# A change to a kernel

A Trainium2 kernel in Tile for eight cores. Each change is traced through the code before it is run; then its result is given, and at the end why.

## The inputs

From the reference program:

~~~python
kernel_name = 'mk_prb_d1_jaxref_r4_aecf13'
~~~

The reference program's inputs, by name, type and shape, before any split over the cores:

~~~text
L0_attn_x: bfloat16 [8, 512, 256]
L0_attn_Wq: bfloat16 [256, 1024]
L0_attn_Wk: bfloat16 [256, 256]
L0_attn_Wv: bfloat16 [256, 256]
L0_attn_Wo: bfloat16 [1024, 256]
L0_ffn_Wq: bfloat16 [256, 256]
L0_ffn_bq: bfloat16 [256]
L0_ffn_Wk: bfloat16 [256, 256]
L0_ffn_bk: bfloat16 [256]
L0_ffn_Wv: bfloat16 [256, 256]
L0_ffn_bv: bfloat16 [256]
L0_ffn_Wo: bfloat16 [256, 256]
L0_ffn_bo: bfloat16 [256]
L0_ffn_router_w: bfloat16 [256, 1]
L0_ffn_router_b: bfloat16 [1]
L0_ffn_W1: bfloat16 [4, 256, 1024]
L0_ffn_b1: bfloat16 [4, 1024]
L0_ffn_W2: bfloat16 [4, 1024, 256]
L0_ffn_b2: bfloat16 [4, 256]
L0_ffn_ln1_g: bfloat16 [256]
L0_ffn_ln1_b: bfloat16 [256]
L0_ffn_ln2_g: bfloat16 [256]
L0_ffn_ln2_b: bfloat16 [256]
~~~

## The kernel

This version passes the check below.

~~~python
import math
import numpy as np
import ml_dtypes
from concourse import mybir
import concourse.tile as tile
from concourse.libnrt import PhysicalAddress, get_dma_mask_from_physical, logical_to_physical_core_id
BF = mybir.dt.bfloat16
F32 = mybir.dt.float32
A = mybir.AluOpType
AF = mybir.ActivationFunctionType
X = mybir.AxisListType.X
L, D, H, KV, HD, FF, E = 512, 256, 16, 4, 64, 1024, 4
P = 128
MAGIC = 12582912.0
def input_shard_spec():
    return {"L0_attn_x": (("core_a", "core_b", "hbm"), None, None)}
def _rope_tables():
    inv = (1.0 / 10000.0 ** (np.arange(0, HD, 2, dtype=np.float32) / HD)).astype(np.float32)
    fr = np.arange(L, dtype=np.float32)[:, None] * inv[None, :]
    c = np.cos(fr).T
    s = np.sin(fr).T
    t = np.stack([np.tile(c, (4, 1)), np.tile(s, (4, 1))], axis=1)
    return t.astype(ml_dtypes.bfloat16)
def _alibi_table():
    start = 2.0 ** (-2.0 ** (-(math.log2(H) - 3)))
    slopes = np.array([start * start ** i for i in range(H)])
    k = np.arange(L, dtype=np.float64)
    w = np.exp(slopes[None, :] * (k[:, None] - (L - 1)))
    return w.reshape(4, P, H).transpose(1, 0, 2).astype(np.float32).copy()
def kernel(tc, ins, outs):
    nc = tc.nc
    out = outs[0]
    nc_allow = nc.allow_non_contiguous_dma(reason="small bias loads")
    nc_allow.__enter__()
    lp = nc.allow_low_precision(reason="bf16 activations")
    lp.__enter__()
    rope_d = nc.inline_tensor(_rope_tables(), name="rope_tab")
    alibi_d = nc.inline_tensor(_alibi_table(), name="alibi_tab")
    ident_d = nc.inline_tensor(np.eye(P).astype(ml_dtypes.bfloat16), name="ident_tab")
    with tc.sbuf_pool(name="const", bufs=1) as cp, tc.sbuf_pool(name="work", bufs=1) as wp, \
            tc.sbuf_pool(name="rot", bufs=2) as rp, tc.sbuf_pool(name="small", bufs=4) as sp, \
            tc.psum_pool(name="ps_s", bufs=3) as ps_s, tc.psum_pool(name="ps_mm", bufs=2) as ps_mm:
        ps_pv = ps_mm
        xs = cp.tile([P, 4, D], BF, name="xs")
        xv = ins["L0_attn_x"][0].rearrange("(t p) d -> p t d", p=P)
        ident = cp.tile([P, P], BF, name="ident")
        wpq = cp.tile([P, 2, H, 32], BF, name="wpq")
        wpk = cp.tile([P, 2, H, 32], BF, name="wpk")
        bq = cp.tile([P, 4], BF, name="bq")
        bk = cp.tile([P, 4], BF, name="bk")
        bqf = cp.tile([P, 4], F32, name="bqf")
        bkf = cp.tile([P, 4], F32, name="bkf")
        dum = cp.tile([P, 1], F32, name="dum")
        nc.vector.memset(dum[:], 1.0)
        nc.vector.memset(bq[:], 0.0)
        nc.vector.memset(bk[:], 0.0)
        nc.vector.memset(wpq[:], 0.0)
        nc.vector.memset(wpk[:], 0.0)
        def load_w(name, n, eng):
            src = ins[name]
            t = cp.tile([P, src.shape[0] // P, n], BF, name="w_" + name)
            eng.dma_start(t[:], src[:, :].rearrange("(c p) n -> p c n", p=P))
            return t
        def bcast(name):
            t = cp.tile([P, D], BF, name="bc_" + name)
            nc.sync.dma_start(t[:], ins[name].rearrange("(o d) -> o d", o=1).broadcast_to([P, D]))
            return t
        nc.sync.dma_start(xs[:, 0, :], xv[:, 0, :])
        nc.scalar.dma_start(xs[:, 1, :], xv[:, 1, :])
        nc.sync.dma_start(xs[:, 2, :], xv[:, 2, :])
        nc.scalar.dma_start(xs[:, 3, :], xv[:, 3, :])
        fwq = load_w("L0_ffn_Wq", D, nc.sync)
        fwk = load_w("L0_ffn_Wk", D, nc.scalar)
        nc.gpsimd.dma_start(ident[:], ident_d[:, :])
        nc.scalar.activation(dum[:], dum[:], AF.Sqrt)
        for (dst, nm) in ((bq, "L0_ffn_bq"), (bk, "L0_ffn_bk")):
            for j in range(4):
                nc.sync.dma_start(dst[32 * j:32 * j + 16, :], ins[nm].rearrange("(t j i) -> j i t", j=4, i=16)[j])
        fwv = load_w("L0_ffn_Wv", D, nc.sync)
        bvb = bcast("L0_ffn_bv")
        awk = load_w("L0_attn_Wk", KV * HD, nc.sync)
        awq = load_w("L0_attn_Wq", H * HD, nc.sync)
        rope = cp.tile([P, 2, L], BF, name="rope")
        nc.sync.dma_start(rope[:], rope_d[:, :, :])
        awv = load_w("L0_attn_Wv", KV * HD, nc.sync)
        alibi = cp.tile([P, 4, H], F32, name="alibi")
        nc.sync.dma_start(alibi[:], alibi_d[:, :, :])
        bob = bcast("L0_ffn_bo")
        fwo = load_w("L0_ffn_Wo", D, nc.sync)
        g1 = bcast("L0_ffn_ln1_g")
        b1l = bcast("L0_ffn_ln1_b")
        rwb = cp.tile([P, D], BF, name="rwb")
        nc.sync.dma_start(rwb[:], ins["L0_ffn_router_w"].rearrange("d o -> o d").broadcast_to([P, D]))
        rbb = cp.tile([P, 1], BF, name="rbb")
        nc.sync.dma_start(rbb[:], ins["L0_ffn_router_b"].rearrange("(o d) -> o d", o=1).broadcast_to([P, 1]))
        w1 = cp.tile([P, E, 2, FF], BF, name="w1")
        w2 = cp.tile([P, E, 8, D], BF, name="w2")
        for e in range(E):
            nc.sync.dma_start(w1[:, e], ins["L0_ffn_W1"][e].rearrange("(c p) n -> p c n", p=P))
            nc.sync.dma_start(w2[:, e], ins["L0_ffn_W2"][e].rearrange("(c p) n -> p c n", p=P))
        b1T = cp.tile([P, E * 8], BF, name="b1T")
        nc.sync.dma_start(b1T[:], ins["L0_ffn_b1"].rearrange("e (f p) -> p (e f)", p=P))
        b2b = cp.tile([P, E, D], BF, name="b2b")
        nc.sync.dma_start(b2b[:], ins["L0_ffn_b2"].rearrange("(o e) d -> o e d", o=1).broadcast_to([P, E, D]))
        awo = load_w("L0_attn_Wo", D, nc.sync)
        g2 = bcast("L0_ffn_ln2_g")
        b2l = bcast("L0_ffn_ln2_b")
        def ln_stats(src_of, rstd_eng, name):
            mv = sp.tile([P, 4, 2], F32, name="mv", tag="mv")
            for t in range(4):
                st = sp.tile([P, 6], F32, name="st", tag="st")
                nc.vector.bn_stats(st[:], src_of(t))
                nc.vector.bn_aggr(mv[:, t, :], st[:])
            rstd = sp.tile([P, 4], F32, name="rstd", tag="rstd")
            if rstd_eng == "act":
                nc.vector.tensor_scalar(rstd[:], mv[:, :, 1], 1e-5, None, op0=A.add)
                nc.scalar.activation(rstd[:], rstd[:], AF.Sqrt)
                nc.vector.reciprocal(rstd[:], rstd[:])
            else:
                ve = sp.tile([P, 4], F32, name="ve", tag="ve")
                nc.gpsimd.tensor_scalar(ve[:], mv[:, :, 1], 1e-5, None, op0=A.add)
                nc.gpsimd.tensor_tensor(rstd[:], ve[:], mhalf[:], op=A.pow)
            return mv, rstd
        mhalf = cp.tile([P, 4], F32, name="mhalf")
        nc.gpsimd.memset(mhalf[:], -0.5)
        def transpose_to(dst, src_of, n_src, n_blk, engs):
            for b in range(n_blk):
                pt = ps_mm.tile([P, 4 * P], BF, name="pt", tag="mm")
                for t in range(n_src):
                    nc.tensor.transpose(pt[:, t * P:(t + 1) * P], src_of(t, b), ident[:])
                engs[b % len(engs)](dst[:, b, :], pt[:, :])
        act_copy = lambda o, i: nc.scalar.copy(o, i)
        dve_copy = lambda o, i: nc.vector.tensor_copy(o, i)
        mv, rstd = ln_stats(lambda t: xs[:, t, :], "act", "ln0")
        xn = cp.tile([P, 4, D], F32, name="xn")
        xnb = cp.tile([P, 4, D], BF, name="xnb")
        for t in range(4):
            nc.vector.tensor_scalar(xnb[:, t, :], xs[:, t, :], mv[:, t, 0:1], rstd[:, t:t + 1], op0=A.subtract, op1=A.mult)
        xnT = cp.tile([P, 2, L], BF, name="xnT")
        transpose_to(xnT, lambda t, b: xnb[:, t, b * P:(b + 1) * P], 4, 2, [act_copy, dve_copy])
        nc.scalar.activation(dum[:], dum[:], AF.Exp)
        fq = cp.tile([P, 4, L], BF, name="fq")
        fk = cp.tile([P, 4, L], BF, name="fk")
        def pad_cols(w, c, t):
            if t < 3:
                return w[:, c, t * 64:t * 64 + 80]
            return w[:, c, t * 64:t * 64 + 64]
        def proj_ffn_qk(w, bias, dst, t, eng):
            pm = ps_mm.tile([P, L], F32, name="pm", tag="mm")
            wp_ = wpad[w]
            for c in range(2):
                nc.tensor.matmul(pm[:], wp_[:, c, t * P:(t + 1) * P], xnT[:, c, :], start=(c == 0), stop=(c == 1))
            nc.vector.tensor_scalar(dst[:, t, :], pm[:], bias[:, t:t + 1], None, op0=A.add)
        wpad = {}
        nc.gpsimd.tensor_copy(bqf[:], bq[:])
        nc.gpsimd.tensor_copy(bkf[:], bk[:])
        for nm, w, wt in (("q", fwq, wpq), ("k", fwk, wpk)):
            for c in range(2):
                nc.gpsimd.tensor_copy(wt[:, c, :, 0:16], w[:, c, :].rearrange("p (h i) -> p h i", i=16))
            wpad[nm] = wt[:].rearrange("p c h i -> p c (h i)")
        for t in range(4):
            proj_ffn_qk("q", bqf, fq, t, None)
            proj_ffn_qk("k", bkf, fk, t, None)
        vf = cp.tile([P, 4, H, 17], BF, name="vf")
        nc.gpsimd.memset(vf[:, :, :, 16:17], 1.0)
        for t in range(4):
            pm = ps_mm.tile([P, L], F32, name="pm", tag="mm")
            for c in range(2):
                nc.tensor.matmul(pm[:, 0:D], xnT[:, c, t * P:(t + 1) * P], fwv[:, c, :], start=(c == 0), stop=(c == 1))
            nc.vector.tensor_tensor(vf[:, t, :, 0:16], pm[:, 0:D].rearrange("p (h i) -> p h i", i=16),
                                    bvb[:].rearrange("p (h i) -> p h i", i=16), op=A.add)
        for t in range(4):
            nc.gpsimd.tensor_scalar(xn[:, t, :], xs[:, t, :], mv[:, t, 0:1], rstd[:, t:t + 1], op0=A.subtract, op1=A.mult)
        def scores_exp(pt, kt, mms, scale):
            ss = [ps_s.tile([P, 2, L], F32, name="s", tag="s") for _ in range(2)]
            lists = [mms(j, kt) for j in range(4)]
            n = len(lists[0])
            for i in range(n):
                for j in range(4):
                    l_, r_ = lists[j][i]
                    nc.tensor.matmul(ss[j // 2][:, j % 2, :], l_, r_, start=(i == 0), stop=(i == n - 1))
            for half in range(2):
                nc.scalar.activation(pt[:, 2 * half:2 * half + 2, kt, :], ss[half][:], AF.Exp, scale=scale)
        fa = cp.tile([P, 4, D], BF, name="fa")
        def ffn_pv(pt, t):
            pv = ps_pv.tile([P, 4, 4, 17], F32, name="pvf", tag="mm")
            for j in range(4):
                for qt in range(4):
                    for kt in range(4):
                        nc.tensor.matmul(pv[:, j, qt, :], pt[:, j, kt, qt * P:(qt + 1) * P], vf[:, kt, 4 * t + j, :],
                                         start=(kt == 0), stop=(kt == 3))
            rec = sp.tile([P, 4, 4], F32, name="recf", tag="recf")
            nc.vector.reciprocal(rec[:], pv[:, :, :, 16])
            for qt in range(4):
                nc.vector.tensor_tensor(fa[:, qt, t * 64:(t + 1) * 64].rearrange("p (j i) -> p j i", i=16),
                                        pv[:, :, qt, 0:16],
                                        rec[:, :, qt:qt + 1].broadcast_to([P, 4, 16]), op=A.mult)
        for t in range(4):
            pt = rp.tile([P, 4, 4, L], BF, name="pt_f", tag="ptile")
            def mms(j, kt, t=t):
                return [(fk[32 * j:32 * j + 16, t, kt * P:(kt + 1) * P], fq[32 * j:32 * j + 16, t, :])]
            for kt in range(4):
                scores_exp(pt, kt, mms, 0.25)
            ffn_pv(pt, t)
        q1 = cp.tile([P, 5, 2, L], BF, name="q1")
        def proj_rope(w_of, dst):
            pms = []
            for half in range(2):
                pm = ps_mm.tile([P, L], F32, name="pm", tag="mm")
                for c in range(2):
                    nc.tensor.matmul(pm[:], w_of(c, half), xnT[:, c, :], start=(c == 0), stop=(c == 1))
                pms.append(pm)
            tmps = []
            for half in range(2):
                for cs in range(2):
                    tm = rp.tile([P, L], BF, name="rt%d%d" % (half, cs))
                    nc.vector.tensor_tensor(tm[:], pms[half][:], rope[:, cs, :], op=A.mult)
                    tmps.append(tm)
            nc.vector.tensor_tensor(dst[:, 0, :], tmps[0][:], tmps[3][:], op=A.subtract)
            nc.vector.tensor_tensor(dst[:, 1, :], tmps[2][:], tmps[1][:], op=A.add)
        awkr = cp.tile([P, 2, 2, KV, 32], BF, name="awkr")
        awqr = cp.tile([P, 2, 4, 2, KV, 32], BF, name="awqr")
        for c in range(2):
            for s in range(2):
                nc.gpsimd.tensor_copy(awkr[:, c, s], awk[:, c, :].rearrange("p (g s f) -> p s g f", g=4, s=2)[:, s])
                nc.gpsimd.tensor_copy(awqr[:, c, :, s], awq[:, c, :].rearrange("p (g t s f) -> p s t g f", g=4, t=4, s=2)[:, s])
        proj_rope(lambda c, half: awkr[:, c, half].rearrange("p g f -> p (g f)"), q1[:, 4])
        for t in range(4):
            proj_rope(lambda c, half: awqr[:, c, t, half].rearrange("p g f -> p (g f)"), q1[:, t])
        vw = cp.tile([P, 4, H, 66], BF, name="vw")
        nc.gpsimd.memset(vw[:, :, :, 65:66], 1.0)
        nc.gpsimd.tensor_copy(vw[:, :, :, 64], alibi[:])
        va = cp.tile([P, 4, KV * HD], BF, name="va")
        for t in range(4):
            pm = ps_mm.tile([P, L], F32, name="pm", tag="mm")
            for c in range(2):
                nc.tensor.matmul(pm[:, 0:D], xnT[:, c, t * P:(t + 1) * P], awv[:, c, :], start=(c == 0), stop=(c == 1))
            nc.vector.tensor_copy(va[:, t, :], pm[:, 0:D])
            for g in range(4):
                nc.gpsimd.tensor_tensor(vw[:, t, 4 * g:4 * g + 4, 0:64],
                                        va[:, t, g * 64:(g + 1) * 64].rearrange("p (o d) -> p o d", o=1).broadcast_to([P, 4, 64]),
                                        alibi[:, t, 4 * g:4 * g + 4].rearrange("p (g o) -> p g o", o=1).broadcast_to([P, 4, 64]),
                                        op=A.mult)
        aa = cp.tile([P, 4, H * HD], BF, name="aa")
        def attn_pv(pt, t, g):
            h = 4 * g + t
            pv = ps_pv.tile([P, 4, 66], F32, name="pva", tag="mm")
            for qt in range(4):
                for kt in range(4):
                    nc.tensor.matmul(pv[:, qt, :], pt[:, g, kt, qt * P:(qt + 1) * P], vw[:, kt, h, :],
                                     start=(kt == 0), stop=(kt == 3))
            rec = sp.tile([P, 4], F32, name="reca", tag="reca")
            nc.vector.reciprocal(rec[:], pv[:, :, 64])
            nc.vector.tensor_tensor(aa[:, :, h * 64:(h + 1) * 64], pv[:, :, 0:64],
                                    rec[:].rearrange("p (q o) -> p q o", o=1).broadcast_to([P, 4, 64]), op=A.mult)
        r1 = cp.tile([P, 4, D], F32, name="r1")
        x1b = cp.tile([P, 4, D], BF, name="x1b")
        x1T = cp.tile([P, 2, L], BF, name="x1T")
        onehot = cp.tile([P, 4, E], F32, name="onehot")
        acc = cp.tile([P, 4, D], F32, name="acc")
        def ffn_post():
            for t in range(4):
                nc.gpsimd.tensor_tensor(xn[:, t, :], xn[:, t, :], bob[:], op=A.add)
            faT = cp.tile([P, 2, L], BF, name="faT")
            transpose_to(faT, lambda t, b: fa[:, t, b * P:(b + 1) * P], 4, 2, [dve_copy])
            for t in range(4):
                pm = ps_mm.tile([P, L], F32, name="pm", tag="mm")
                for c in range(2):
                    nc.tensor.matmul(pm[:, 0:D], faT[:, c, t * P:(t + 1) * P], fwo[:, c, :], start=(c == 0), stop=(c == 1))
                nc.vector.tensor_tensor(r1[:, t, :], pm[:, 0:D], xn[:, t, :], op=A.add)
            mv1, rstd1 = ln_stats(lambda t: r1[:, t, :], "pool", "ln1")
            for t in range(4):
                nc.vector.tensor_scalar(r1[:, t, :], r1[:, t, :], mv1[:, t, 0:1], rstd1[:, t:t + 1], op0=A.subtract, op1=A.mult)
                nc.vector.tensor_tensor(r1[:, t, :], r1[:, t, :], g1[:], op=A.mult)
                nc.vector.tensor_tensor(r1[:, t, :], r1[:, t, :], b1l[:], op=A.add)
                nc.vector.tensor_copy(x1b[:, t, :], r1[:, t, :])
            transpose_to(x1T, lambda t, b: x1b[:, t, b * P:(b + 1) * P], 4, 2, [dve_copy])
            keys = sp.tile([P, 4], F32, name="keys")
            for t in range(4):
                scr = sp.tile([P, D], F32, name="scr", tag="scr")
                nc.vector.scalar_tensor_tensor(scr[:], r1[:, t, :], 1.0, rwb[:], op0=A.mult, op1=A.mult, accum_out=keys[:, t:t + 1])
            rbf = sp.tile([P, 1], F32, name="rbf")
            nc.vector.tensor_copy(rbf[:], rbb[:])
            nc.vector.tensor_scalar(keys[:], keys[:], rbf[:, 0:1], None, op0=A.add)
            def floor_(src, nm):
                r = sp.tile([P, 4], F32, name="fl" + nm)
                gt = sp.tile([P, 4], F32, name="gt" + nm)
                nc.vector.tensor_scalar(r[:], src[:], MAGIC, MAGIC, op0=A.add, op1=A.subtract)
                nc.vector.tensor_tensor(gt[:], r[:], src[:], op=A.is_gt)
                nc.vector.tensor_tensor(r[:], r[:], gt[:], op=A.subtract)
                return r
            fl = floor_(keys, "a")
            q4 = sp.tile([P, 4], F32, name="q4")
            nc.vector.tensor_scalar(q4[:], fl[:], 0.25, None, op0=A.mult)
            fq4 = floor_(q4, "b")
            ei = sp.tile([P, 4], F32, name="ei")
            nc.vector.scalar_tensor_tensor(ei[:], fq4[:], -4.0, fl[:], op0=A.mult, op1=A.add)
            for e in range(E):
                nc.vector.tensor_scalar(onehot[:, :, e], ei[:], float(e), None, op0=A.is_equal)
        b1f = cp.tile([P, E * 8], F32, name="b1f")
        def moe_h(e, ft, hT):
            pm = ps_mm.tile([P, L], F32, name="pm", tag="mm")
            for c in range(2):
                nc.tensor.matmul(pm[:], w1[:, e, c, ft * P:(ft + 1) * P], x1T[:, c, :], start=(c == 0), stop=(c == 1))
            nc.vector.tensor_scalar(hT[:, ft, :], pm[:], b1f[:, e * 8 + ft:e * 8 + ft + 1], 0.0, op0=A.add, op1=A.max)
        def moe_y(e, t, hT):
            pm = ps_mm.tile([P, L], F32, name="pm", tag="mm")
            for ft in range(8):
                nc.tensor.matmul(pm[:, 0:D], hT[:, ft, t * P:(t + 1) * P], w2[:, e, ft, :], start=(ft == 0), stop=(ft == 7))
            if e == 0:
                base = r1[:, t, :]
            else:
                base = acc[:, t, :]
            nc.vector.scalar_tensor_tensor(acc[:, t, :], pm[:, 0:D], onehot[:, t, e:e + 1], base, op0=A.mult, op1=A.add)
        def moe_b2():
            for t in range(4):
                for e in range(E):
                    nc.vector.scalar_tensor_tensor(r1[:, t, :], b2b[:, e, :], onehot[:, t, e:e + 1], r1[:, t, :], op0=A.mult, op1=A.add)
        ffn_post()
        nc.gpsimd.tensor_copy(b1f[:], b1T[:])
        moe_b2()
        hTs = {}
        def moe_step(i):
            e, k = divmod(i, 12)
            if k == 0:
                hTs[e] = rp.tile([P, 8, L], BF, name="hT", tag="hT")
            if k < 8:
                moe_h(e, k, hTs[e])
            else:
                moe_y(e, k - 8, hTs[e])
        step = 0
        for t in range(4):
            pt = rp.tile([P, 4, 4, L], BF, name="pt_a", tag="ptile")
            def mms(g, kt, t=t):
                return [(q1[32 * g:32 * g + 32, 4, s, kt * P:(kt + 1) * P], q1[32 * g:32 * g + 32, t, s, :]) for s in range(2)]
            for kt in range(4):
                scores_exp(pt, kt, mms, 0.125)
                for _ in range(3):
                    moe_step(step)
                    step += 1
            for g in range(4):
                attn_pv(pt, t, g)
        mv2, rstd2 = ln_stats(lambda t: acc[:, t, :], "pool", "ln2")
        for t in range(4):
            nc.vector.tensor_scalar(acc[:, t, :], acc[:, t, :], mv2[:, t, 0:1], rstd2[:, t:t + 1], op0=A.subtract, op1=A.mult)
            nc.vector.tensor_tensor(acc[:, t, :], acc[:, t, :], g2[:], op=A.mult)
            nc.vector.tensor_tensor(acc[:, t, :], acc[:, t, :], b2l[:], op=A.add)
            nc.vector.tensor_tensor(acc[:, t, :], acc[:, t, :], xs[:, t, :], op=A.add)
        aT = cp.tile([P, 8, L], BF, name="aT")
        transpose_to(aT, lambda t, b: aa[:, t, b * P:(b + 1) * P], 4, 8, [dve_copy])
        mine = cp.tile([P, 4, D], BF, name="mine")
        every = rp.tile([P, 8, 4 * D], BF, name="every", tag="ptile")
        for t in range(4):
            pm = ps_mm.tile([P, L], F32, name="pm", tag="mm")
            for m in range(8):
                nc.tensor.matmul(pm[:, 0:D], aT[:, m, t * P:(t + 1) * P], awo[:, m, :], start=(m == 0), stop=(m == 7))
            nc.vector.tensor_tensor(mine[:, t, :], pm[:, 0:D], acc[:, t, :], op=A.add)
        ev = every[:].rearrange("p r (t d) -> p r t d", d=D)
        with tc.collective(replica_groups=[list(range(8))], shared_outs=[every[:]], sems=2) as cc:
            for arm in tc.SwitchCoreId([mybir.EngineType.Pool, mybir.EngineType.SP, mybir.EngineType.Activation], n=128):
                rank = arm.logical % 8
                base = arm.logical - rank
                dst = logical_to_physical_core_id(base, arm.node_id_4)
                dpa = PhysicalAddress.from_phys(dst, node_id=arm.node_id_4)
                masks = []
                for r in range(8):
                    src = logical_to_physical_core_id(base + r, arm.node_id_4)
                    masks.append(bin(get_dma_mask_from_physical(src, dst)).count("1") if r else 0)
                if rank == 0:
                    cc.wait_entry_barrier(synchronizes=[every[:]])
                    for hf in range(2):
                        ts = slice(2 * hf, 2 * hf + 2)
                        nc.sync.dma_start(out[0].rearrange("(t p) d -> p t d", p=P)[:, ts], mine[:, ts])
                        cc.wait_inc(cc.sems[hf], sum(masks), acquire=[every[:]])
                        for r in range(1, 8):
                            (nc.sync if r % 2 else nc.scalar).dma_start(out[r].rearrange("(t p) d -> p t d", p=P)[:, ts], ev[:, r, ts, :])
                else:
                    m = get_dma_mask_from_physical(int(arm) % 128, dst)
                    for hf in range(2):
                        ts = slice(2 * hf, 2 * hf + 2)
                        cc.remote_dma(ev[:, rank, ts, :].rearrange("p t d -> p (t d)"), mine[:, ts].rearrange("p t d -> p (t d)"),
                                      remote_sem=cc.sems[hf], pid=dpa.pnc, routing_id=dpa.rid, dma_engine_mask=m)
    lp.__exit__(None, None, None)
    nc_allow.__exit__(None, None, None)
~~~

## The check

Each version is built for the chip and then run in the instruction-level simulator with its race detector on. The run must end, and the outputs must be finite and agree with the reference within bounds. A version can fail by a data race, a semaphore race, a deadlock, NaN or inf, wrong values, a read of memory that it has not written, or a refusal by the build. The simulator fills memory that was never written with NaN and refuses most reads of bytes that still belong to an earlier tile. Tile gives a tile its slot at its first write; tiles of one tag take their slots in the order in which the code first writes them, while other ready work may be reordered; a deadlock over slots is found when the kernel is built.

## Change 1, to the kernel above

~~~diff
--- before.py
+++ after.py
@@ -50,10 +50,12 @@
         bk = cp.tile([P, 4], BF, name="bk")
         bqf = cp.tile([P, 4], F32, name="bqf")
         bkf = cp.tile([P, 4], F32, name="bkf")
+        mhalf = cp.tile([P, 4], F32, name="mhalf")
         dum = cp.tile([P, 1], F32, name="dum")
         nc.vector.memset(dum[:], 1.0)
         nc.vector.memset(bq[:], 0.0)
         nc.vector.memset(bk[:], 0.0)
+        nc.vector.memset(mhalf[:], -0.5)
         nc.vector.memset(wpq[:], 0.0)
         nc.vector.memset(wpk[:], 0.0)
         def load_w(name, n, eng):
@@ -65,23 +67,25 @@
             t = cp.tile([P, D], BF, name="bc_" + name)
             nc.sync.dma_start(t[:], ins[name].rearrange("(o d) -> o d", o=1).broadcast_to([P, D]))
             return t
+        def load_bias(dst, nm, eng):
+            for j in range(4):
+                eng.dma_start(dst[32 * j:32 * j + 16, :], ins[nm].rearrange("(t j i) -> j i t", j=4, i=16)[j])
         nc.sync.dma_start(xs[:, 0, :], xv[:, 0, :])
         nc.scalar.dma_start(xs[:, 1, :], xv[:, 1, :])
         nc.sync.dma_start(xs[:, 2, :], xv[:, 2, :])
         nc.scalar.dma_start(xs[:, 3, :], xv[:, 3, :])
+        fwk = load_w("L0_ffn_Wk", D, nc.gpsimd)
         fwq = load_w("L0_ffn_Wq", D, nc.sync)
-        fwk = load_w("L0_ffn_Wk", D, nc.scalar)
         nc.gpsimd.dma_start(ident[:], ident_d[:, :])
-        nc.scalar.activation(dum[:], dum[:], AF.Sqrt)
-        for (dst, nm) in ((bq, "L0_ffn_bq"), (bk, "L0_ffn_bk")):
-            for j in range(4):
-                nc.sync.dma_start(dst[32 * j:32 * j + 16, :], ins[nm].rearrange("(t j i) -> j i t", j=4, i=16)[j])
+        load_bias(bk, "L0_ffn_bk", nc.scalar)
+        nc.scalar.activation(dum[:], dum[:], AF.Exp)
+        load_bias(bq, "L0_ffn_bq", nc.sync)
         fwv = load_w("L0_ffn_Wv", D, nc.sync)
         bvb = bcast("L0_ffn_bv")
         awk = load_w("L0_attn_Wk", KV * HD, nc.sync)
-        awq = load_w("L0_attn_Wq", H * HD, nc.sync)
         rope = cp.tile([P, 2, L], BF, name="rope")
         nc.sync.dma_start(rope[:], rope_d[:, :, :])
+        awq = load_w("L0_attn_Wq", H * HD, nc.sync)
         awv = load_w("L0_attn_Wv", KV * HD, nc.sync)
         alibi = cp.tile([P, 4, H], F32, name="alibi")
         nc.sync.dma_start(alibi[:], alibi_d[:, :, :])
@@ -93,84 +97,70 @@
         nc.sync.dma_start(rwb[:], ins["L0_ffn_router_w"].rearrange("d o -> o d").broadcast_to([P, D]))
         rbb = cp.tile([P, 1], BF, name="rbb")
         nc.sync.dma_start(rbb[:], ins["L0_ffn_router_b"].rearrange("(o d) -> o d", o=1).broadcast_to([P, 1]))
+        b1T = cp.tile([P, E * 8], BF, name="b1T")
+        nc.sync.dma_start(b1T[:], ins["L0_ffn_b1"].rearrange("e (f p) -> p (e f)", p=P))
         w1 = cp.tile([P, E, 2, FF], BF, name="w1")
         w2 = cp.tile([P, E, 8, D], BF, name="w2")
+        b2b = cp.tile([P, E, D], BF, name="b2b")
+        nc.sync.dma_start(b2b[:], ins["L0_ffn_b2"].rearrange("(o e) d -> o e d", o=1).broadcast_to([P, E, D]))
         for e in range(E):
             nc.sync.dma_start(w1[:, e], ins["L0_ffn_W1"][e].rearrange("(c p) n -> p c n", p=P))
             nc.sync.dma_start(w2[:, e], ins["L0_ffn_W2"][e].rearrange("(c p) n -> p c n", p=P))
-        b1T = cp.tile([P, E * 8], BF, name="b1T")
-        nc.sync.dma_start(b1T[:], ins["L0_ffn_b1"].rearrange("e (f p) -> p (e f)", p=P))
-        b2b = cp.tile([P, E, D], BF, name="b2b")
-        nc.sync.dma_start(b2b[:], ins["L0_ffn_b2"].rearrange("(o e) d -> o e d", o=1).broadcast_to([P, E, D]))
         awo = load_w("L0_attn_Wo", D, nc.sync)
         g2 = bcast("L0_ffn_ln2_g")
         b2l = bcast("L0_ffn_ln2_b")
-        def ln_stats(src_of, rstd_eng, name):
+        def ln_stats(src_of, name):
             mv = sp.tile([P, 4, 2], F32, name="mv", tag="mv")
+            rstd = sp.tile([P, 4], F32, name="rstd", tag="rstd")
+            ve = sp.tile([P, 4], F32, name="ve", tag="ve")
             for t in range(4):
                 st = sp.tile([P, 6], F32, name="st", tag="st")
                 nc.vector.bn_stats(st[:], src_of(t))
                 nc.vector.bn_aggr(mv[:, t, :], st[:])
-            rstd = sp.tile([P, 4], F32, name="rstd", tag="rstd")
-            if rstd_eng == "act":
-                nc.vector.tensor_scalar(rstd[:], mv[:, :, 1], 1e-5, None, op0=A.add)
-                nc.scalar.activation(rstd[:], rstd[:], AF.Sqrt)
-                nc.vector.reciprocal(rstd[:], rstd[:])
-            else:
-                ve = sp.tile([P, 4], F32, name="ve", tag="ve")
-                nc.gpsimd.tensor_scalar(ve[:], mv[:, :, 1], 1e-5, None, op0=A.add)
-                nc.gpsimd.tensor_tensor(rstd[:], ve[:], mhalf[:], op=A.pow)
+                if t % 2:
+                    r = slice(t - 1, t + 1)
+                    nc.gpsimd.tensor_scalar(ve[:, r], mv[:, r, 1], 1e-5, None, op0=A.add)
+                    nc.gpsimd.tensor_tensor(rstd[:, r], ve[:, r], mhalf[:, r], op=A.pow)
             return mv, rstd
-        mhalf = cp.tile([P, 4], F32, name="mhalf")
-        nc.gpsimd.memset(mhalf[:], -0.5)
-        def transpose_to(dst, src_of, n_src, n_blk, engs):
-            for b in range(n_blk):
+        def transpose_to(dst, src_of, n_src, blks, engs):
+            for i, b in enumerate(blks):
                 pt = ps_mm.tile([P, 4 * P], BF, name="pt", tag="mm")
                 for t in range(n_src):
                     nc.tensor.transpose(pt[:, t * P:(t + 1) * P], src_of(t, b), ident[:])
-                engs[b % len(engs)](dst[:, b, :], pt[:, :])
+                engs[i % len(engs)](dst[:, b, :], pt[:, :])
         act_copy = lambda o, i: nc.scalar.copy(o, i)
         dve_copy = lambda o, i: nc.vector.tensor_copy(o, i)
-        mv, rstd = ln_stats(lambda t: xs[:, t, :], "act", "ln0")
+        mv, rstd = ln_stats(lambda t: xs[:, t, :], "ln0")
         xn = cp.tile([P, 4, D], F32, name="xn")
         xnb = cp.tile([P, 4, D], BF, name="xnb")
         for t in range(4):
             nc.vector.tensor_scalar(xnb[:, t, :], xs[:, t, :], mv[:, t, 0:1], rstd[:, t:t + 1], op0=A.subtract, op1=A.mult)
+        for nm, w, wt in (("k", fwk, wpk), ("q", fwq, wpq)):
+            for c in range(2):
+                nc.gpsimd.tensor_copy(wt[:, c, :, 0:16], w[:, c, :].rearrange("p (h i) -> p h i", i=16))
+        nc.gpsimd.tensor_copy(bkf[:], bk[:])
+        nc.gpsimd.tensor_copy(bqf[:], bq[:])
         xnT = cp.tile([P, 2, L], BF, name="xnT")
-        transpose_to(xnT, lambda t, b: xnb[:, t, b * P:(b + 1) * P], 4, 2, [act_copy, dve_copy])
-        nc.scalar.activation(dum[:], dum[:], AF.Exp)
+        transpose_to(xnT, lambda t, b: xnb[:, t, b * P:(b + 1) * P], 4, range(2), [act_copy, dve_copy])
         fq = cp.tile([P, 4, L], BF, name="fq")
         fk = cp.tile([P, 4, L], BF, name="fk")
-        def pad_cols(w, c, t):
-            if t < 3:
-                return w[:, c, t * 64:t * 64 + 80]
-            return w[:, c, t * 64:t * 64 + 64]
-        def proj_ffn_qk(w, bias, dst, t, eng):
-            pm = ps_mm.tile([P, L], F32, name="pm", tag="mm")
-            wp_ = wpad[w]
+        def proj_ffn_qk(wt, bias, dst, t, act=False):
+            pm = ps_mm.tile([P, L], F32, name="pm", tag="mm")
+            wp_ = wt[:].rearrange("p c h i -> p c (h i)")
             for c in range(2):
                 nc.tensor.matmul(pm[:], wp_[:, c, t * P:(t + 1) * P], xnT[:, c, :], start=(c == 0), stop=(c == 1))
-            nc.vector.tensor_scalar(dst[:, t, :], pm[:], bias[:, t:t + 1], None, op0=A.add)
-        wpad = {}
-        nc.gpsimd.tensor_copy(bqf[:], bq[:])
-        nc.gpsimd.tensor_copy(bkf[:], bk[:])
-        for nm, w, wt in (("q", fwq, wpq), ("k", fwk, wpk)):
-            for c in range(2):
-                nc.gpsimd.tensor_copy(wt[:, c, :, 0:16], w[:, c, :].rearrange("p (h i) -> p h i", i=16))
-            wpad[nm] = wt[:].rearrange("p c h i -> p c (h i)")
-        for t in range(4):
-            proj_ffn_qk("q", bqf, fq, t, None)
-            proj_ffn_qk("k", bkf, fk, t, None)
+            if act:
+                nc.scalar.activation(dst[:, t, :], pm[:], AF.Identity, bias=bias[:, t:t + 1])
+            else:
+                nc.vector.tensor_scalar(dst[:, t, :], pm[:], bias[:, t:t + 1], None, op0=A.add)
         vf = cp.tile([P, 4, H, 17], BF, name="vf")
         nc.gpsimd.memset(vf[:, :, :, 16:17], 1.0)
-        for t in range(4):
+        def proj_vf(t):
             pm = ps_mm.tile([P, L], F32, name="pm", tag="mm")
             for c in range(2):
                 nc.tensor.matmul(pm[:, 0:D], xnT[:, c, t * P:(t + 1) * P], fwv[:, c, :], start=(c == 0), stop=(c == 1))
             nc.vector.tensor_tensor(vf[:, t, :, 0:16], pm[:, 0:D].rearrange("p (h i) -> p h i", i=16),
                                     bvb[:].rearrange("p (h i) -> p h i", i=16), op=A.add)
-        for t in range(4):
-            nc.gpsimd.tensor_scalar(xn[:, t, :], xs[:, t, :], mv[:, t, 0:1], rstd[:, t:t + 1], op0=A.subtract, op1=A.mult)
         def scores_exp(pt, kt, mms, scale):
             ss = [ps_s.tile([P, 2, L], F32, name="s", tag="s") for _ in range(2)]
             lists = [mms(j, kt) for j in range(4)]
@@ -182,56 +172,46 @@
             for half in range(2):
                 nc.scalar.activation(pt[:, 2 * half:2 * half + 2, kt, :], ss[half][:], AF.Exp, scale=scale)
         fa = cp.tile([P, 4, D], BF, name="fa")
-        def ffn_pv(pt, t):
-            pv = ps_pv.tile([P, 4, 4, 17], F32, name="pvf", tag="mm")
-            for j in range(4):
+        pvs = {}
+        def ffn_pv(pt, t, js):
+            if js[0] == 0:
+                pvs[t] = ps_mm.tile([P, 4, 4, 17], F32, name="pvf", tag="mm")
+            pv = pvs[t]
+            for j in js:
                 for qt in range(4):
                     for kt in range(4):
                         nc.tensor.matmul(pv[:, j, qt, :], pt[:, j, kt, qt * P:(qt + 1) * P], vf[:, kt, 4 * t + j, :],
                                          start=(kt == 0), stop=(kt == 3))
+            if js[-1] != 3:
+                return
             rec = sp.tile([P, 4, 4], F32, name="recf", tag="recf")
             nc.vector.reciprocal(rec[:], pv[:, :, :, 16])
             for qt in range(4):
                 nc.vector.tensor_tensor(fa[:, qt, t * 64:(t + 1) * 64].rearrange("p (j i) -> p j i", i=16),
                                         pv[:, :, qt, 0:16],
                                         rec[:, :, qt:qt + 1].broadcast_to([P, 4, 16]), op=A.mult)
-        for t in range(4):
-            pt = rp.tile([P, 4, 4, L], BF, name="pt_f", tag="ptile")
-            def mms(j, kt, t=t):
-                return [(fk[32 * j:32 * j + 16, t, kt * P:(kt + 1) * P], fq[32 * j:32 * j + 16, t, :])]
-            for kt in range(4):
-                scores_exp(pt, kt, mms, 0.25)
-            ffn_pv(pt, t)
         q1 = cp.tile([P, 5, 2, L], BF, name="q1")
         def proj_rope(w_of, dst):
-            pms = []
+            tmps = []
             for half in range(2):
                 pm = ps_mm.tile([P, L], F32, name="pm", tag="mm")
                 for c in range(2):
                     nc.tensor.matmul(pm[:], w_of(c, half), xnT[:, c, :], start=(c == 0), stop=(c == 1))
-                pms.append(pm)
-            tmps = []
-            for half in range(2):
                 for cs in range(2):
                     tm = rp.tile([P, L], BF, name="rt%d%d" % (half, cs))
-                    nc.vector.tensor_tensor(tm[:], pms[half][:], rope[:, cs, :], op=A.mult)
+                    nc.vector.tensor_tensor(tm[:], pm[:], rope[:, cs, :], op=A.mult)
                     tmps.append(tm)
-            nc.vector.tensor_tensor(dst[:, 0, :], tmps[0][:], tmps[3][:], op=A.subtract)
-            nc.vector.tensor_tensor(dst[:, 1, :], tmps[2][:], tmps[1][:], op=A.add)
+            nc.gpsimd.tensor_tensor(dst[:, 0, :], tmps[0][:], tmps[3][:], op=A.subtract)
+            nc.gpsimd.tensor_tensor(dst[:, 1, :], tmps[2][:], tmps[1][:], op=A.add)
         awkr = cp.tile([P, 2, 2, KV, 32], BF, name="awkr")
         awqr = cp.tile([P, 2, 4, 2, KV, 32], BF, name="awqr")
-        for c in range(2):
-            for s in range(2):
-                nc.gpsimd.tensor_copy(awkr[:, c, s], awk[:, c, :].rearrange("p (g s f) -> p s g f", g=4, s=2)[:, s])
-                nc.gpsimd.tensor_copy(awqr[:, c, :, s], awq[:, c, :].rearrange("p (g t s f) -> p s t g f", g=4, t=4, s=2)[:, s])
-        proj_rope(lambda c, half: awkr[:, c, half].rearrange("p g f -> p (g f)"), q1[:, 4])
-        for t in range(4):
+        def proj_k1():
+            proj_rope(lambda c, half: awkr[:, c, half].rearrange("p g f -> p (g f)"), q1[:, 4])
+        def proj_q1(t):
             proj_rope(lambda c, half: awqr[:, c, t, half].rearrange("p g f -> p (g f)"), q1[:, t])
         vw = cp.tile([P, 4, H, 66], BF, name="vw")
-        nc.gpsimd.memset(vw[:, :, :, 65:66], 1.0)
-        nc.gpsimd.tensor_copy(vw[:, :, :, 64], alibi[:])
         va = cp.tile([P, 4, KV * HD], BF, name="va")
-        for t in range(4):
+        def proj_va(t):
             pm = ps_mm.tile([P, L], F32, name="pm", tag="mm")
             for c in range(2):
                 nc.tensor.matmul(pm[:, 0:D], xnT[:, c, t * P:(t + 1) * P], awv[:, c, :], start=(c == 0), stop=(c == 1))
@@ -244,7 +224,7 @@
         aa = cp.tile([P, 4, H * HD], BF, name="aa")
         def attn_pv(pt, t, g):
             h = 4 * g + t
-            pv = ps_pv.tile([P, 4, 66], F32, name="pva", tag="mm")
+            pv = ps_mm.tile([P, 4, 66], F32, name="pva", tag="mm")
             for qt in range(4):
                 for kt in range(4):
                     nc.tensor.matmul(pv[:, qt, :], pt[:, g, kt, qt * P:(qt + 1) * P], vw[:, kt, h, :],
@@ -258,29 +238,32 @@
         x1T = cp.tile([P, 2, L], BF, name="x1T")
         onehot = cp.tile([P, 4, E], F32, name="onehot")
         acc = cp.tile([P, 4, D], F32, name="acc")
+        b2s = cp.tile([P, 4, D], F32, name="b2s")
+        b1f = cp.tile([P, E * 8], F32, name="b1f")
+        def ln_apply(dst, mvx, rstdx, g, b):
+            for t in range(4):
+                nc.vector.scalar_tensor_tensor(dst[:, t, :], dst[:, t, :], mvx[:, t, 0:1], g, op0=A.subtract, op1=A.mult)
+                nc.vector.scalar_tensor_tensor(dst[:, t, :], dst[:, t, :], rstdx[:, t:t + 1], b(t), op0=A.mult, op1=A.add)
+                yield t
         def ffn_post():
-            for t in range(4):
-                nc.gpsimd.tensor_tensor(xn[:, t, :], xn[:, t, :], bob[:], op=A.add)
             faT = cp.tile([P, 2, L], BF, name="faT")
-            transpose_to(faT, lambda t, b: fa[:, t, b * P:(b + 1) * P], 4, 2, [dve_copy])
+            transpose_to(faT, lambda t, b: fa[:, t, b * P:(b + 1) * P], 4, range(2), [dve_copy])
             for t in range(4):
                 pm = ps_mm.tile([P, L], F32, name="pm", tag="mm")
                 for c in range(2):
                     nc.tensor.matmul(pm[:, 0:D], faT[:, c, t * P:(t + 1) * P], fwo[:, c, :], start=(c == 0), stop=(c == 1))
                 nc.vector.tensor_tensor(r1[:, t, :], pm[:, 0:D], xn[:, t, :], op=A.add)
-            mv1, rstd1 = ln_stats(lambda t: r1[:, t, :], "pool", "ln1")
-            for t in range(4):
-                nc.vector.tensor_scalar(r1[:, t, :], r1[:, t, :], mv1[:, t, 0:1], rstd1[:, t:t + 1], op0=A.subtract, op1=A.mult)
-                nc.vector.tensor_tensor(r1[:, t, :], r1[:, t, :], g1[:], op=A.mult)
-                nc.vector.tensor_tensor(r1[:, t, :], r1[:, t, :], b1l[:], op=A.add)
-                nc.vector.tensor_copy(x1b[:, t, :], r1[:, t, :])
-            transpose_to(x1T, lambda t, b: x1b[:, t, b * P:(b + 1) * P], 4, 2, [dve_copy])
+            mv1, rstd1 = ln_stats(lambda t: r1[:, t, :], "ln1")
+            for t in ln_apply(r1, mv1, rstd1, g1[:], lambda t: b1l[:]):
+                nc.gpsimd.tensor_copy(x1b[:, t, :], r1[:, t, :])
+            transpose_to(x1T, lambda t, b: x1b[:, t, b * P:(b + 1) * P], 4, range(2), [dve_copy])
+        def router():
             keys = sp.tile([P, 4], F32, name="keys")
             for t in range(4):
                 scr = sp.tile([P, D], F32, name="scr", tag="scr")
                 nc.vector.scalar_tensor_tensor(scr[:], r1[:, t, :], 1.0, rwb[:], op0=A.mult, op1=A.mult, accum_out=keys[:, t:t + 1])
             rbf = sp.tile([P, 1], F32, name="rbf")
-            nc.vector.tensor_copy(rbf[:], rbb[:])
+            nc.gpsimd.tensor_copy(rbf[:], rbb[:])
             nc.vector.tensor_scalar(keys[:], keys[:], rbf[:, 0:1], None, op0=A.add)
             def floor_(src, nm):
                 r = sp.tile([P, 4], F32, name="fl" + nm)
@@ -297,28 +280,29 @@
             nc.vector.scalar_tensor_tensor(ei[:], fq4[:], -4.0, fl[:], op0=A.mult, op1=A.add)
             for e in range(E):
                 nc.vector.tensor_scalar(onehot[:, :, e], ei[:], float(e), None, op0=A.is_equal)
-        b1f = cp.tile([P, E * 8], F32, name="b1f")
+            for t in range(4):
+                for e in range(E):
+                    if e == 0:
+                        nc.gpsimd.tensor_scalar(b2s[:, t, :], b2b[:, e, :], onehot[:, t, e:e + 1], None, op0=A.mult)
+                    else:
+                        nc.gpsimd.scalar_tensor_tensor(b2s[:, t, :], b2b[:, e, :], onehot[:, t, e:e + 1], b2s[:, t, :], op0=A.mult, op1=A.add)
         def moe_h(e, ft, hT):
             pm = ps_mm.tile([P, L], F32, name="pm", tag="mm")
             for c in range(2):
                 nc.tensor.matmul(pm[:], w1[:, e, c, ft * P:(ft + 1) * P], x1T[:, c, :], start=(c == 0), stop=(c == 1))
-            nc.vector.tensor_scalar(hT[:, ft, :], pm[:], b1f[:, e * 8 + ft:e * 8 + ft + 1], 0.0, op0=A.add, op1=A.max)
+            bias = b1f[:, e * 8 + ft:e * 8 + ft + 1]
+            if ft % 3 == 2:
+                nc.scalar.activation(hT[:, ft, :], pm[:], AF.Relu, bias=bias)
+            else:
+                nc.vector.tensor_scalar(hT[:, ft, :], pm[:], bias, 0.0, op0=A.add, op1=A.max)
         def moe_y(e, t, hT):
             pm = ps_mm.tile([P, L], F32, name="pm", tag="mm")
             for ft in range(8):
                 nc.tensor.matmul(pm[:, 0:D], hT[:, ft, t * P:(t + 1) * P], w2[:, e, ft, :], start=(ft == 0), stop=(ft == 7))
-            if e == 0:
-                base = r1[:, t, :]
-            else:
-                base = acc[:, t, :]
-            nc.vector.scalar_tensor_tensor(acc[:, t, :], pm[:, 0:D], onehot[:, t, e:e + 1], base, op0=A.mult, op1=A.add)
-        def moe_b2():
-            for t in range(4):
-                for e in range(E):
-                    nc.vector.scalar_tensor_tensor(r1[:, t, :], b2b[:, e, :], onehot[:, t, e:e + 1], r1[:, t, :], op0=A.mult, op1=A.add)
-        ffn_post()
-        nc.gpsimd.tensor_copy(b1f[:], b1T[:])
-        moe_b2()
+            base = r1 if e == 0 else acc
+            nc.vector.scalar_tensor_tensor(acc[:, t, :], pm[:, 0:D], onehot[:, t, e:e + 1], base[:, t, :], op0=A.mult, op1=A.add)
+            if e == 2:
+                nc.gpsimd.tensor_tensor(acc[:, t, :], acc[:, t, :], b2s[:, t, :], op=A.add)
         hTs = {}
         def moe_step(i):
             e, k = divmod(i, 12)
@@ -328,32 +312,93 @@
                 moe_h(e, k, hTs[e])
             else:
                 moe_y(e, k - 8, hTs[e])
-        step = 0
-        for t in range(4):
-            pt = rp.tile([P, 4, 4, L], BF, name="pt_a", tag="ptile")
-            def mms(g, kt, t=t):
-                return [(q1[32 * g:32 * g + 32, 4, s, kt * P:(kt + 1) * P], q1[32 * g:32 * g + 32, t, s, :]) for s in range(2)]
-            for kt in range(4):
-                scores_exp(pt, kt, mms, 0.125)
-                for _ in range(3):
-                    moe_step(step)
-                    step += 1
-            for g in range(4):
-                attn_pv(pt, t, g)
-        mv2, rstd2 = ln_stats(lambda t: acc[:, t, :], "pool", "ln2")
-        for t in range(4):
-            nc.vector.tensor_scalar(acc[:, t, :], acc[:, t, :], mv2[:, t, 0:1], rstd2[:, t:t + 1], op0=A.subtract, op1=A.mult)
-            nc.vector.tensor_tensor(acc[:, t, :], acc[:, t, :], g2[:], op=A.mult)
-            nc.vector.tensor_tensor(acc[:, t, :], acc[:, t, :], b2l[:], op=A.add)
-            nc.vector.tensor_tensor(acc[:, t, :], acc[:, t, :], xs[:, t, :], op=A.add)
         aT = cp.tile([P, 8, L], BF, name="aT")
-        transpose_to(aT, lambda t, b: aa[:, t, b * P:(b + 1) * P], 4, 8, [dve_copy])
+        proj_ffn_qk(wpk, bkf, fk, 0)
+        proj_ffn_qk(wpq, bqf, fq, 0, act=True)
+        pts = {}
+        moe_i = [0]
+        def batch(b):
+            t, kt = divmod(b, 4)
+            if t < 4:
+                if kt == 0:
+                    pts[t] = rp.tile([P, 4, 4, L], BF, name="pt_f", tag="ptile")
+                scores_exp(pts[t], kt, lambda j, kt: [(fk[32 * j:32 * j + 16, t, kt * P:(kt + 1) * P], fq[32 * j:32 * j + 16, t, :])], 0.25)
+            else:
+                if kt == 0:
+                    pts[t] = rp.tile([P, 4, 4, L], BF, name="pt_a", tag="ptile")
+                scores_exp(pts[t], kt, lambda g, kt: [(q1[32 * g:32 * g + 32, 4, s, kt * P:(kt + 1) * P],
+                                                       q1[32 * g:32 * g + 32, t - 4, s, :]) for s in range(2)], 0.125)
+        def moe(n):
+            for _ in range(n):
+                if moe_i[0] < 48:
+                    moe_step(moe_i[0])
+                    moe_i[0] += 1
+        def weights_reorder():
+            for c in range(2):
+                for s in range(2):
+                    nc.gpsimd.tensor_copy(awkr[:, c, s], awk[:, c, :].rearrange("p (g s f) -> p s g f", g=4, s=2)[:, s])
+            for c in range(2):
+                for s in range(2):
+                    nc.gpsimd.tensor_copy(awqr[:, c, :, s], awq[:, c, :].rearrange("p (g t s f) -> p s t g f", g=4, t=4, s=2)[:, s])
+        def xn_f32():
+            for t in range(4):
+                nc.gpsimd.tensor_scalar(xn[:, t, :], xs[:, t, :], mv[:, t, 0:1], rstd[:, t:t + 1], op0=A.subtract, op1=A.mult)
+                nc.gpsimd.tensor_tensor(xn[:, t, :], xn[:, t, :], bob[:], op=A.add)
+        def vw_init():
+            nc.gpsimd.memset(vw[:, :, :, 65:66], 1.0)
+            nc.gpsimd.tensor_copy(vw[:, :, :, 64], alibi[:])
+            nc.gpsimd.tensor_copy(b1f[:], b1T[:])
+        def xs_b2():
+            for t in range(4):
+                nc.gpsimd.tensor_tensor(xn[:, t, :], xs[:, t, :], b2l[:], op=A.add)
+        def aT_blocks(blks, engs):
+            transpose_to(aT, lambda t, b: aa[:, t, b * P:(b + 1) * P], 4, blks, engs)
+        fill = {
+            0: [lambda: proj_ffn_qk(wpk, bkf, fk, 1), lambda: proj_ffn_qk(wpq, bqf, fq, 1)],
+            1: [lambda: proj_vf(0), lambda: proj_vf(1)],
+            2: [lambda: proj_vf(2), lambda: proj_vf(3)],
+            3: [lambda: proj_ffn_qk(wpk, bkf, fk, 2), lambda: proj_ffn_qk(wpq, bqf, fq, 2), weights_reorder],
+            4: [lambda: ffn_pv(pts[0], 0, [0, 1])],
+            5: [lambda: ffn_pv(pts[0], 0, [2, 3])],
+            6: [lambda: proj_ffn_qk(wpk, bkf, fk, 3), lambda: proj_ffn_qk(wpq, bqf, fq, 3)],
+            7: [proj_k1],
+            8: [lambda: ffn_pv(pts[1], 1, [0, 1])],
+            9: [lambda: ffn_pv(pts[1], 1, [2, 3]), xn_f32],
+            10: [lambda: proj_q1(0)],
+            11: [vw_init, lambda: proj_va(0), lambda: proj_va(1)],
+            12: [lambda: ffn_pv(pts[2], 2, [0, 1])],
+            13: [lambda: ffn_pv(pts[2], 2, [2, 3])],
+            14: [lambda: proj_q1(1)],
+            15: [lambda: proj_va(2), lambda: proj_va(3)],
+            16: [lambda: ffn_pv(pts[3], 3, [0, 1])],
+            17: [lambda: ffn_pv(pts[3], 3, [2, 3])],
+            18: [ffn_post, lambda: proj_q1(2)],
+            19: [router, lambda: moe(2)],
+            20: [lambda: attn_pv(pts[4], 0, 0), lambda: proj_q1(3), lambda: moe(2), xs_b2],
+        }
+        for k in range(1, 4):
+            fill[20 + k] = [lambda k=k: attn_pv(pts[4], 0, k), lambda: moe(4)]
+        for k in range(4):
+            fill[24 + k] = [lambda k=k: attn_pv(pts[5], 1, k), lambda: moe(4)]
+            fill[28 + k] = [lambda k=k: attn_pv(pts[6], 2, k), lambda: moe(4)]
+        fill[28].insert(1, lambda: aT_blocks([0, 2], [dve_copy]))
+        fill[29].insert(1, lambda: aT_blocks([4, 6], [dve_copy]))
+        for b in range(32):
+            batch(b)
+            for f in fill.get(b, []):
+                f()
+        for g in range(4):
+            attn_pv(pts[7], 3, g)
+        moe(48)
+        mv2, rstd2 = ln_stats(lambda t: acc[:, t, :], "ln2")
+        list(ln_apply(acc, mv2, rstd2, g2[:], lambda t: xn[:, t, :]))
+        aT_blocks([1, 3, 5, 7], [act_copy, dve_copy])
         mine = cp.tile([P, 4, D], BF, name="mine")
         every = rp.tile([P, 8, 4 * D], BF, name="every", tag="ptile")
         for t in range(4):
             pm = ps_mm.tile([P, L], F32, name="pm", tag="mm")
-            for m in range(8):
-                nc.tensor.matmul(pm[:, 0:D], aT[:, m, t * P:(t + 1) * P], awo[:, m, :], start=(m == 0), stop=(m == 7))
+            for i, m in enumerate((0, 2, 4, 6, 1, 3, 5, 7)):
+                nc.tensor.matmul(pm[:, 0:D], aT[:, m, t * P:(t + 1) * P], awo[:, m, :], start=(i == 0), stop=(i == 7))
             nc.vector.tensor_tensor(mine[:, t, :], pm[:, 0:D], acc[:, t, :], op=A.add)
         ev = every[:].rearrange("p r (t d) -> p r t d", d=D)
         with tc.collective(replica_groups=[list(range(8))], shared_outs=[every[:]], sems=2) as cc:
~~~

### Trace

1. Hunks in order.
 - `mhalf` moves to the top and is set on VectorE.
 - `load_bias` replaces the bias loop. `fwk` loads from the GpSimd queue, `bk` from ScalarE's. The dummy activation becomes Exp.
 - Loads of `rope`, `awq`, `b1T`, `b2b` are reordered.
 - `ln_stats` always uses GpSimd pow, in pairs of columns.
 - `transpose_to` takes a block list.
 - `proj_ffn_qk` may use ScalarE Identity.
 - `ffn_pv` is split over two calls, with its "mm" tile kept in `pvs`.
 - `proj_rope` keeps one "mm" tile at a time and ends on GpSimd.
 - `ln_apply`, `router`, `b2s` (4096 B) are new; `moe_b2` goes.
 - `moe_h` uses ScalarE Relu for some tiles.
 - A `fill` table drives 32 batches. `xn` is reused for `xs + b2l`. The `aT` transposes are split. The output matmul order is 0,2,4,6,1,3,5,7.

2. Is every bias and constant written before its read? `nc.vector.memset(mhalf[:], -0.5)` precedes the first `ln_stats`. `bk` and `bq` are zeroed, then 16 rows of each 32 are loaded, then copied to `bkf`, `bqf`. Rows 32j+16 to 32j+31 stay zero, and `wpk`, `wpq` are zero in columns 16:32. Tile orders the different queues through the shared tiles.

3. `ln_stats`: at t=1, `r` is 0:2; at t=3, 2:4. All four columns of `ve` and `rstd` are written. GpSimd sees only SBUF operands, and pow with two tensors already stood in the earlier code. The tags mv, rstd, ve are used three times with bufs=4, so ln0's `mv`, kept until `xn_f32` at batch 9, loses no slot.

4. PSUM space: three "s" tiles of 2×512×4 = 4096 B take 6 banks and two "mm" tiles take 2, 8 in all. `pvf` is 4·4·17·4 = 1088 B, one bank.

5. Can the split `pvf` tile block "mm"? `fill[4]` opens it, `batch(5)` writes only tag "s", and `fill[5]` closes it with js [2, 3]. The pairs 8/9, 12/13, 16/17 are alike: the continuation comes first in its list and no "mm" tile is first written between. `xn_f32` at 9 touches no PSUM. A later projection hoisted early would use the second slot, and `pvf`'s remaining matmuls need only `pt` and `vf`, both independent of it. No cycle.

6. Does splitting upset the accumulation? Each (j, qt) runs kt 0..3 with nothing of the same bank between, starting with `start=(kt == 0)`. The first_mm flag clears bits, not data, so finished groups keep their sums. VectorE reads only after j=3.

7. "ptile", two slots, written in order. `pts[2]` at batch 8 needs `pts[0]` done, last read in `fill[5]`. `pts[3]` at 12 needs `pts[1]`, read in 9. `pts[4]` at 16 needs 13; `pts[5]` at 20 needs 17; `pts[6]` at 24 needs `pts[4]`, read in 23; `pts[7]` at 28 needs `pts[5]`, read in 27. `every` needs `pts[6]`, read in 31. Each release stands earlier in the code. `every` is the ninth tile of its tag as before, and rank 0 still waits with `cc.wait_entry_barrier(synchronizes=[every[:]])`.

8. Producers against batches. `fk`, `fq`: t=0 before the loop, t=1 at fill 0 (needed at 4), t=2 at 3 (needed at 8), t=3 at 6 (needed at 12). `vf` is complete at fill 2, first read at 4. `awkr`, `awqr` are filled at 3, read at 7 and 10. `q1[:, 4]` comes at 7 and `q1[:, 0]` at 10, read at 16; t=1 at 14, read at 20; t=2 at 18, read at 24; t=3 at 20, read at 28. `vw` columns 64 and 65 come at 11 and its data by 15, read at 20. `fa` finishes at 17, `ffn_post` runs at 18. Nothing is read early.

9. Late binding: the lambdas in `batch` use its local `t` and are called at once; the loops bind `k=k`. `pts[4]` is looked up at call time.

10. MoE count: 2 at 19, 2 at 20, 12 at 21 to 23, 32 at 24 to 31, total 48, so the closing `moe(48)` does nothing. `b1f` is filled in `vw_init` at 11, `x1T` at 18, `onehot` in `router` before the first step. hT[2] starts at step 24, and hT[0] is last read at step 11.

11. Is the b2 term kept? It was added to `r1`; now `b2s` sums the same four products and `if e == 2` adds it to each `acc[:, t]` once. Expert 3 then accumulates on top. Same sum.

12. `ln_apply` gives (x − mean)·g, then ·rstd + b, equal algebra. At the end b is `xn[:, t, :]`, rewritten by `xs_b2` at fill 20 as xs + b2l. The `bob` form of `xn` was read by `ffn_post` at 18, earlier, so Tile holds the write for those reads.

13. `aT` blocks: block b holds heads 2b and 2b+1, with h = 4g + t. Even blocks are t = 0, 1, finished at fill 27 and transposed at 28 and 29. Odd blocks are t = 2, 3 and come after the final `attn_pv(pts[7], 3, g)`. The last matmul covers all eight m, starting at i=0 and stopping at i=7.

14. SBUF bytes per partition. Const, large tiles: weights and tables 61,504; xn to va 46,464; aa to mine 37,056 with `b2s`; total 145,024, plus seven small tiles padded to 32 B, 224. Rot: ptile 32,768, hT 16,384, four rt tags 8,192, total 57,344. Small: scr 4,096 and others 1,920, total 6,016. Sum 208,608. The Trainium skill gives about 208 KiB usable, so about 4,200 B remain.

15. Operand rules. ScalarE Identity and Relu read PSUM with a [P, 1] fp32 bias, which the skill allows. `nc.gpsimd.scalar_tensor_tensor` on SBUF operands is new on that engine; the skill does not say whether the builder accepts it there. Its neighbours, pointer-scalar `tensor_scalar` and `tensor_tensor`, are already GpSimd work in this kernel. No GpSimd operand lies in PSUM.

16. Numerics: the router's floor acts on slightly regrouped fp32 arithmetic. `xnb`, `fa` and the rest were bf16 before, a far coarser perturbation, so the rounding change is minor.

17. Forecast: no fault is certain or likely. The riskiest access is the reuse of `xn` by `xs_b2`, closed by `ffn_post` standing at 18 and `xs_b2` at 20 under Tile's tracking. Remaining doubts are the GpSimd `scalar_tensor_tensor` and the margin of about 4,200 B. The version should pass.

Verdict before the run: it passes the check (chance of passing: 81 in 100).

### Result

The version was refused by the build.

~~~text
ValueError: I-986: Engine Pool is invalid for TensorScalarPtr instruction. Must be DVE. A scalar_tensor_tensor runs only on the Vector engine (DVE), and the compiler refuses the program. Use nc.vector.scalar_tensor_tensor
~~~

## Trying a fix

Steps 15 and 17 of the trace left this open as a doubt: the message's TensorScalarPtr on engine Pool is the `nc.gpsimd.scalar_tensor_tensor` that `router` issues on `b2s[:, t, :]` for e = 1 to 3, twelve times in all. A repair has to keep the product and sum off that instruction or move it to VectorE.

~~~diff
--- before.py
+++ after.py
@@ -286,5 +286,5 @@
                         nc.gpsimd.tensor_scalar(b2s[:, t, :], b2b[:, e, :], onehot[:, t, e:e + 1], None, op0=A.mult)
                     else:
-                        nc.gpsimd.scalar_tensor_tensor(b2s[:, t, :], b2b[:, e, :], onehot[:, t, e:e + 1], b2s[:, t, :], op0=A.mult, op1=A.add)
+                        nc.vector.scalar_tensor_tensor(b2s[:, t, :], b2b[:, e, :], onehot[:, t, e:e + 1], b2s[:, t, :], op0=A.mult, op1=A.add)
         def moe_h(e, ft, hT):
             pm = ps_mm.tile([P, L], F32, name="pm", tag="mm")
~~~

VectorE already ran this instruction form on `b2b` and `onehot` in `moe_b2`, so the refusal goes. No tile is added, and the space total stays as it was. Tile orders the GpSimd product for e = 0 before the VectorE sums, and those before the GpSimd add at e = 2. What remains is a fault that the early refusal hid, such as slot order, SBUF space or the regrouped router arithmetic. Chance of passing: 82 in 100.

The patched version passed the check.

The run confirms that the VectorE form of the multiply-add is accepted and that no second fault lay behind the refusal; the patched version was not run on a chip. The patch cures the fault without adding more order than the sums need. It gives up part of the move to GpSimd: twelve instructions return to VectorE, while the e == 0 products and the adds in `moe_y` stay. No other printed line needs the same mending.

## Why change 1 failed

The deciding rule comes from the message: `scalar_tensor_tensor` belongs to the Vector engine alone. The message names the instruction and not its two operations, which here are a multiply and an add. The starting kernel kept to it, because `moe_b2` formed the same products and sums on `nc.vector`. The change carried them to GpSimd in their fused form, and where the operands lie made no difference to the refusal.

On a chip. The build refuses this version, so no program exists and nothing reaches a chip.

The trace in hindsight. Step 15 reached the right line and let it go. It leaned on the neighbours of the fused form, pointer-scalar `tensor_scalar` and `tensor_tensor`. Those are other instructions, and their acceptance says nothing about this one. Step 17 then ranked the reuse of `xn` as the riskiest access and left this as a remaining doubt. Its statement that no fault was certain or likely, and its forecast of a pass, were false.

The printed code gave a warning: every `scalar_tensor_tensor` in the starting kernel, in `ffn_post`, `moe_y` and `moe_b2`, is issued on `nc.vector`, while its GpSimd arithmetic uses only `tensor_scalar` and `tensor_tensor`. That does not prove the rule, but it deserved more weight.

Recounted, the other sums hold: 208,608 bytes, about 4,200 left, and 48 MoE steps. The space doubt in step 17 was not the fault: the patched version has the same tiles and builds.

To carry over. When a change moves an operation from VectorE to GpSimd, check that exact instruction on the new engine, not its relatives: by the message, `scalar_tensor_tensor` is refused on Pool, while the patched version, which passes, runs `tensor_tensor` and pointer-scalar `tensor_scalar` there.
